# A change to a kernel

A Trainium2 kernel in raw Bass. Each change is traced through the code before it is run; then its result is given, and at the end why.

## The inputs

From the reference program:

~~~python
kernel_name = 'mk_prb_d1_jaxref_r8_6bd542'
~~~

The reference program's inputs, by name, type and shape:

~~~text
L0_attn_x: float32 [8, 512, 128]
L0_attn_delta: float32 [128, 2, 1]
L0_attn_alpha: float32 [128, 2, 1]
L0_attn_beta: float32 [128, 2, 1]
L0_attn_gamma: float32 [128, 2]
L0_attn_omega: float32 [128]
L0_ffn_Wg: float32 [4, 128, 4]
L0_ffn_bg: float32 [4, 4]
L0_ffn_W1: float32 [4, 128, 512]
L0_ffn_b1: float32 [4, 512]
L0_ffn_W2: float32 [4, 512, 128]
L0_ffn_b2: float32 [4, 128]
~~~

## The kernel

This version passes the check below.

~~~python
from contextlib import ExitStack
import concourse.bass as bass
from concourse import mybir
F32 = mybir.dt.float32
F32R = mybir.dt.float32r
I32 = mybir.dt.int32
ALU = mybir.AluOpType
ACT = mybir.ActivationFunctionType
AX_X = mybir.AxisListType.X
def ema_and_routed_ffn_kernel(nc, x, delta, alpha, beta, gamma, omega, Wg, bg, W1, b1, W2, b2, out):
    B, T, H = x.shape
    R, _, E = Wg.shape
    F = W1.shape[2]
    N = delta.shape[1]
    P = 128
    FC = F // P
    STEPS = E * FC
    TILES = T // P
    NTILES = B * TILES
    PAIRS = B // 2
    SLOTS = B * R
    LAG = 3
    ZR = 4
    YR = 2
    TR = 4
    CH = B * T // (SLOTS // 2)
    HALVES = T // CH
    LN_EPS = 1e-05
    RSQRT_MAGIC = 0x5F3759DF
    NEWTON = 3
    EARLY = 2
    PER_SLOT = 2
    INTAKE_SLOTS = (B - EARLY) * TILES // PER_SLOT
    EMA_SCALE = (1.0 / N) ** 0.5
    ROWS = E * FC + E + 1
    assert INTAKE_SLOTS % 2 == 0 and EARLY == 2
    assert H == P and T == 512 and SLOTS % 2 == 0 and HALVES == 2 and STEPS == 16
    HI_ON_DVE = (3, 12)
    GATE_T_AT = 13
    TANH_AT = 12
    EARLY_T_AT = 1
    HI_ON_ACT = [j for j in range(STEPS) if j not in HI_ON_DVE]
    x_v = x.rearrange("b (t p) h -> b p t h", p=P)
    out_v = out.rearrange("b (t p) h -> b p t h", p=P)
    with ExitStack() as ctx:
        def sb(name, shape, dt=F32):
            return ctx.enter_context(nc.sbuf_tensor(name, shape, dt))
        def sem(name):
            return ctx.enter_context(nc.semaphore(name))
        x_tok = sb("x_tok", [P, NTILES, H])
        xn_early = sb("xn_early", [P, EARLY, TILES, H])
        xn_pair = sb("xn_pair", [P, PER_SLOT, H])
        xn_T = sb("xn_T", [P, B * T])
        state = sb("state", [P, B * T])
        attn_T = sb("attn_T", [P, B * T])
        w1_raw = sb("w1_raw", [P, E, F])
        w2_raw = sb("w2_raw", [P, E, FC, H])
        w1_hi = sb("w1_hi", [P, E, F], F32R)
        w1_lo = sb("w1_lo", [P, E, F], F32R)
        w2_hi = sb("w2_hi", [P, E, FC, H], F32R)
        w2_lo = sb("w2_lo", [P, E, FC, H], F32R)
        wg_raw = sb("wg_raw", [P, R, E])
        wg_split = sb("wg_split", [P, R, 2, E], F32R)
        bg_bc = sb("bg_bc", [P, R, E])
        rows = sb("rows", [ROWS, P])
        cols = sb("cols", [P, ROWS])
        cur_hi = sb("cur_hi", [P, 2, T], F32R)
        cur_lo = sb("cur_lo", [P, 2, T], F32R)
        h_hi = sb("h_hi", [P, ZR, T], F32R)
        h_lo = sb("h_lo", [P, ZR, T], F32R)
        lg = sb("lg", [P, TILES, E])
        top1 = sb("top1", [P, TILES])
        beats = sb("beats", [P, TILES, E, E])
        ties = sb("ties", [P, TILES, E, E])
        rank = sb("rank", [P, TILES, E])
        half_sel = sb("half_sel", [P, TILES, E])
        below = sb("below", [P, TILES, E])
        below_sel = sb("below_sel", [P, TILES, E])
        gap = sb("gap", [P, TILES])
        gate_arg = sb("gate_arg", [P, TILES, E])
        gate_tanh = sb("gate_tanh", [P, TILES, E])
        gate_w = sb("gate_w", [P, E, TILES])
        gate_T = sb("gate_T", [E * TILES, P])
        gate_rows = nc.dram_tensor("gate_rows", [E, T], F32, kind="Internal").ap()
        gate_bc = sb("gate_bc", [P, 2, E, T])
        weighted = sb("weighted", [P, TR, T])
        ident = sb("ident", [P, P])
        lower = sb("lower", [P, E, E])
        bn = sb("bn", [P, NTILES, 6])
        mv = sb("mv", [P, NTILES, 2])
        var_eps = sb("var_eps", [P, NTILES])
        half_bits = sb("half_bits", [P, NTILES], I32)
        newton = sb("newton", [P, NTILES])
        rstd = sb("rstd", [P, NTILES])
        ema_in = sb("ema_in", [P, 4, N])
        ema_e = sb("ema_e", [P, 2, N])
        ema_s = sb("ema_s", [P, 2, N])
        ema_pa = sb("ema_pa", [P, N])
        ema_q = sb("ema_q", [P, N])
        ema_c = sb("ema_c", [P, 3, N])
        omega_half = sb("omega_half", [P, 1])
        q_tab = sb("q_tab", [P, N, T])
        zeros = sb("zeros", [P, T])
        ema = sb("ema", [P, N, 1 + CH])
        pre = sb("pre", [P, CH])
        pre_tanh = sb("pre_tanh", [P, CH])
        warm = sb("warm", [P, 1])
        z = ctx.enter_context(nc.psum_tensor("z", [P, ZR, T], F32))
        y = ctx.enter_context(nc.psum_tensor("y", [P, YR, T], F32))
        misc = ctx.enter_context(nc.psum_tensor("misc", [P, 2, T], F32))
        b1_col = cols[:, 0:E * FC]
        b2_col = cols[:, E * FC:E * FC + E]
        omega_col = cols[:, E * FC + E:ROWS]
        x_in = [sem(f"x_in{b}") for b in range(EARLY + 1)]
        w1_in = [sem(f"w1_in{e}") for e in range(E)]
        w2_in = [sem(f"w2_in{e}") for e in range(E)]
        rows_in = sem("rows_in")
        gate_in = sem("gate_in")
        ema_coef_in = sem("ema_coef_in")
        ema_out_in = sem("ema_out_in")
        out_done = sem("out_done")
        consts = sem("consts")
        stats = sem("stats")
        rstd_step = sem("rstd_step")
        xn_ready = sem("xn_ready")
        intake_xn = sem("intake_xn")
        intake_psum = sem("intake_psum")
        intake_T = sem("intake_T")
        intake_state = sem("intake_state")
        xnT_psum = sem("xnT_psum")
        xnT_ready = sem("xnT_ready")
        state_ready = sem("state_ready")
        cols_psum = sem("cols_psum")
        cols_ready = sem("cols_ready")
        w_hi = sem("w_hi")
        w_lo = sem("w_lo")
        wg_ready = sem("wg_ready")
        ema_exp = sem("ema_exp")
        ema_chain = sem("ema_chain")
        q_ready = sem("q_ready")
        z_full = sem("z_full")
        gelu_done = sem("gelu_done")
        hi_act = sem("hi_act")
        hi_dve = sem("hi_dve")
        lo_done = sem("lo_done")
        y_full = sem("y_full")
        combined = sem("combined")
        added = sem("added")
        cur_hi_ready = sem("cur_hi_ready")
        cur_ready = sem("cur_ready")
        lg_psum = sem("lg_psum")
        gate_step = sem("gate_step")
        gap_done = sem("gap_done")
        tanh_done = sem("tanh_done")
        gate_ready = sem("gate_ready")
        gateT_psum = sem("gateT_psum")
        gateT_ready = sem("gateT_ready")
        rows_out = sem("rows_out")
        bc_in = [sem(f"bc_in{e}") for e in range(E)]
        ema_step = sem("ema_step")
        pre_tanh_done = sem("pre_tanh_done")
        final_T = sem("final_T")
        final_psum = sem("final_psum")
        final_ready = sem("final_ready")
        GATE_STEPS = 12
        EMA_STEPS = 7
        def wait(eng, s, value):
            if not isinstance(value, int) or value > 0:
                eng.wait_ge(s, value)
        def block_of(k, parity):
            turn = (k - parity) // 2
            return 2 * (turn // R) + parity, turn % R
        def tokens(b, size=T):
            return bass.ds(b * size, size)
        def intake_tokens(k):
            return bass.ds((EARLY * TILES + PER_SLOT * (k - 1)) * P, PER_SLOT * P)
        def run_slots(eng, slot):
            slot(0, 0, first=True)
            with eng.Fori(0, INTAKE_SLOTS // 2) as i:
                slot(2 * i + 1, 1, intake=True)
                slot(2 * i + 2, 0, intake=True)
            with eng.Fori(INTAKE_SLOTS // 2, SLOTS // 2 - 1) as i:
                slot(2 * i + 1, 1)
                slot(2 * i + 2, 0)
            slot(SLOTS - 1, 1, last=True)
        block = ctx.enter_context(nc.Block())
        @block.sync
        def _(sp):
            def load_x(b):
                sp.dma_start(x_tok[:, b * TILES:(b + 1) * TILES, :], x_v[b]).then_inc(x_in[b], 16)
            def load_w2(e):
                sp.dma_start(w2_raw[:, e], W2[e].rearrange("(c p) h -> p c h", p=P)).then_inc(w2_in[e], 16)
            load_x(0)
            load_w2(0)
            load_x(1)
            for e in range(1, E):
                sp.dma_start(w1_raw[:, e], W1[e]).then_inc(w1_in[e], 16)
                load_w2(e)
            sp.wait_ge(rows_in, 48)
            sp.dma_start(x_tok[:, EARLY * TILES:NTILES, :].rearrange("p (b t) h -> p b t h", t=TILES),
                         x[EARLY:B].rearrange("b (t p) h -> p b t h", p=P)).then_inc(x_in[EARLY], 16)
            count_regs = [sp.alloc_register(f"count{n}") for n in range(4)]
            def broadcast_gate(k, parity):
                counts = (k + 1, 16 * k, E * (k - 1), 16 * (k + 1))
                if not isinstance(k, int):
                    for register, count in zip(count_regs, counts):
                        sp.reg_mov(register, count)
                    counts = [sp.snap(register) for register in count_regs]
                transposed, last_in, used, in_dram = counts
                sp.wait_ge(gateT_ready, transposed)
                if not isinstance(k, int) or k > 0:
                    for e in range(E):
                        sp.wait_ge(bc_in[e], last_in)
                sp.dma_start(gate_rows.rearrange("e (t p) -> (e t) p", p=P), gate_T[:]).then_inc(rows_out, 16)
                if not isinstance(k, int) or k > 1:
                    sp.wait_ge(combined, used)
                sp.wait_ge(rows_out, in_dram)
                for e in range(E):
                    sp.dma_start(gate_bc[:, parity, e, :],
                                 gate_rows[e].partition_broadcast(P)).then_inc(bc_in[e], 16)
            broadcast_gate(0, 0)
            broadcast_gate(1, 1)
            with sp.Fori(1, SLOTS // 2) as i:
                broadcast_gate(2 * i, 0)
                broadcast_gate(2 * i + 1, 1)
            for b in range(B):
                sp.wait_ge(final_ready, b + 1)
                sp.dma_start(out_v[b], x_tok[:, b * TILES:(b + 1) * TILES, :]).then_inc(out_done, 16)
            sp.wait_ge(out_done, 16 * B)
        @block.gpsimd
        def _(pool):
            start_reg = pool.alloc_register("start_reg")
            pool.memset(ident[:], 0.0).then_inc(consts, 1)
            pool.wait_ge(consts, 1)
            pool.affine_select(out=ident[:], in_=ident[:], compare_op=ALU.not_equal, fill=1.0, base=0,
                               pattern=[[-1, P]], channel_multiplier=1).then_inc(consts, 1)
            pool.dma_start(wg_raw[:], Wg.rearrange("r h e -> h r e")).then_inc(gate_in, 16)
            pool.dma_start(bg_bc[:].rearrange("p r e -> p (r e)"),
                           bg.rearrange("r e -> (r e)").partition_broadcast(P)).then_inc(gate_in, 16)
            pool.dma_start(ema_in[:, 2, :], beta.rearrange("d n o -> d (n o)")).then_inc(ema_out_in, 16)
            pool.dma_start(ema_in[:, 3, :], gamma).then_inc(ema_out_in, 16)
            pool.memset(lower[:], 0.0).then_inc(consts, 1)
            pool.wait_ge(consts, 3)
            pool.affine_select(out=lower[:], in_=lower[:], compare_op=ALU.is_ge, fill=1.0, base=0,
                               pattern=[[-1, E], [1, E]], channel_multiplier=0).then_inc(consts, 1)
            pool.memset(zeros[:], 0.0).then_inc(consts, 1)
            def tokens_after_wait(b):
                if isinstance(b, int):
                    return tokens(b)
                pool.reg_mov(start_reg, b * T)
                return bass.ds(pool.snap(start_reg, min_val=0, max_val=(B - 1) * T), T)
            def split_state(k, b, parity):
                pool.wait_ge(cur_hi_ready, k + 1)
                at = tokens_after_wait(b)
                pool.tensor_tensor(cur_lo[:, parity, :], state[:, at],
                                   cur_hi[:, parity, :].bitcast(F32), ALU.subtract).then_inc(cur_ready, 1)
            for e in range(E):
                pool.wait_ge(w_hi, 2 * e + 1)
                pool.tensor_tensor(w1_lo[:, e], w1_raw[:, e], w1_hi[:, e].bitcast(F32),
                                   ALU.subtract).then_inc(w_lo, 1)
                pool.wait_ge(w_hi, 2 * e + 2)
                pool.tensor_tensor(w2_lo[:, e], w2_raw[:, e], w2_hi[:, e].bitcast(F32),
                                   ALU.subtract).then_inc(w_lo, 1)
            def scan_multiplier():
                pool.wait_ge(consts, 5)
                pool.wait_ge(q_ready, 1)
                for n in range(N):
                    pool.tensor_scalar(q_tab[:, n, :], zeros[:], ema_q[:, n:n + 1], None, ALU.add).then_inc(consts, 1)
                pool.wait_ge(consts, 5 + N)
                pool.memset(q_tab[:, :, 0:1], 0.0).then_inc(q_ready, 1)
            def slot(k, parity, first=False, last=False, intake=False):
                b, _ = block_of(k, parity)
                if not first:
                    prev, _ = block_of(k - 1, 1 - parity)
                    pool.wait_ge(combined, E * k)
                    pool.wait_ge(added, E * k - 1)
                    at = tokens_after_wait(prev)
                    pool.tensor_tensor(state[:, at], state[:, at], weighted[:, E - 1, :],
                                       ALU.add).then_inc(added, 1)
                if not last:
                    nxt, _ = block_of(k + 1, 1 - parity)
                    split_state(k + 1, nxt, 1 - parity)
                if first:
                    scan_multiplier()
                for e in range(E - 1):
                    if e == 2 and intake:
                        pool.wait_ge(intake_T, k)
                        pool.reg_mov(start_reg, (EARLY * TILES + PER_SLOT * (k - 1)) * P)
                        at = bass.ds(pool.snap(start_reg, min_val=0, max_val=(B * T - PER_SLOT * P)), PER_SLOT * P)
                        pool.tensor_copy(state[:, at], xn_T[:, at]).then_inc(intake_state, 1)
                    if last and e >= 1:
                        pool.wait_ge(ema_step, EMA_STEPS * HALVES * (B - 1) + 1)
                        for f in range(0, B // 2) if e == 1 else range(B // 2, B - 1):
                            pool.wait_ge(added, E * k)
                            pool.tensor_tensor(state[:, tokens(f)], state[:, tokens(f)], attn_T[:, tokens(f)],
                                               ALU.add).then_inc(final_T, 1)
                    pool.wait_ge(combined, E * k + e + 1)
                    wait(pool, added, E * k + e)
                    at = tokens_after_wait(b)
                    pool.tensor_tensor(state[:, at], state[:, at], weighted[:, e, :],
                                       ALU.add).then_inc(added, 1)
            run_slots(pool, slot)
            pool.wait_ge(ema_step, EMA_STEPS * (SLOTS // 2) + 1)
            pool.wait_ge(added, E * SLOTS - 1)
            pool.tensor_tensor(state[:, tokens(B - 1)], state[:, tokens(B - 1)], attn_T[:, tokens(B - 1)],
                               ALU.add).then_inc(added, 1)
        @block.scalar
        def _(act):
            act.dma_start(w1_raw[:, 0], W1[0]).then_inc(w1_in[0], 16)
            for n, v in enumerate((delta, alpha)):
                act.dma_start(ema_in[:, n, :], v.rearrange("d n o -> d (n o)")).then_inc(ema_coef_in, 16)
            act.dma_start(rows[0:E * FC, :], b1.rearrange("e (c p) -> (e c) p", p=P)).then_inc(rows_in, 16)
            act.dma_start(rows[E * FC:E * FC + E, :], b2).then_inc(rows_in, 16)
            act.dma_start(rows[E * FC + E:ROWS, :], omega.rearrange("(o p) -> o p", o=1)).then_inc(rows_in, 16)
            def split_weights_hi(e):
                act.wait_ge(w1_in[e], 16)
                nc.scalar.copy(w1_hi[:, e], w1_raw[:, e]).then_inc(w_hi, 1)
                act.wait_ge(w2_in[e], 16)
                nc.scalar.copy(w2_hi[:, e], w2_raw[:, e]).then_inc(w_hi, 1)
            def early_T(b):
                act.wait_ge(xnT_psum, b + 1)
                if b == 0:
                    act.wait_ge(cur_ready, 1)
                nc.scalar.copy(xn_T[:, tokens(b)], y[:, b, :]).then_inc(xnT_ready, 1)
                nc.scalar.copy(state[:, tokens(b)], y[:, b, :]).then_inc(state_ready, 1)
            split_weights_hi(0)
            act.wait_ge(ema_coef_in, 16 * 2)
            nc.scalar.activation(ema_e[:], ema_in[:, 0:2, :], ACT.Exp, scale=-1.0).then_inc(ema_exp, 1)
            act.wait_ge(consts, 2)
            nc.scalar.activation(warm[:], ident[:, 0:1], ACT.Gelu_apprx_tanh)
            act.wait_ge(cols_psum, 1)
            nc.scalar.copy(cols[:], misc[:, 0, 0:ROWS]).then_inc(cols_ready, 1)
            split_weights_hi(1)
            early_T(0)
            def gate_tanh_of(k):
                act.wait_ge(gate_step, GATE_STEPS * (k + 1))
                nc.scalar.activation(gate_tanh[:], gate_arg[:], ACT.Tanh).then_inc(tanh_done, 1)
            def slot(k, parity, first=False, last=False, intake=False):
                for j in range(STEPS):
                    act.wait_ge(z_full, STEPS * k + j + 1)
                    nc.scalar.activation(z[:, j % ZR, :], z[:, j % ZR, :], ACT.Gelu_apprx_tanh,
                                         bias=b1_col[:, j:j + 1]).then_inc(gelu_done, 1)
                    if j == 11 and parity == 1:
                        c = (k - 1) // 2
                        act.wait_ge(ema_step, EMA_STEPS * (c + 1))
                        nc.scalar.activation(pre_tanh[:], pre[:], ACT.Tanh).then_inc(pre_tanh_done, 1)
                    if j == TANH_AT and not last:
                        gate_tanh_of(k + 1)
                    if j in HI_ON_ACT:
                        act.wait_ge(gelu_done, STEPS * k + j + 1)
                        nc.scalar.copy(h_hi[:, j % ZR, :], z[:, j % ZR, :]).then_inc(hi_act, 1)
                    if first and j == 0:
                        gate_tanh_of(0)
                    if first and j in (1, 4):
                        split_weights_hi(2 if j < 4 else 3)
                    if first and j == EARLY_T_AT + 1:
                        early_T(1)
            act.wait_ge(cols_ready, 1)
            run_slots(act, slot)
        @block.vector
        def _(dve):
            def ln_stats(b):
                t0 = b * TILES
                def sums():
                    dve.wait_ge(x_in[min(b, EARLY)], 16)
                    for t in range(t0, t0 + TILES):
                        ins = dve.bn_stats(bn[:, t, :], x_tok[:, t, :])
                    ins.then_inc(stats, 1)
                def moments():
                    dve.wait_ge(stats, 2 * b + 1)
                    for t in range(t0, t0 + TILES):
                        ins = dve.bn_aggr(mv[:, t, :], bn[:, t, :])
                    ins.then_inc(stats, 1)
                return [sums, moments]
            def ln_rsqrt(b0, b1, n0):
                at = slice(b0 * TILES, b1 * TILES)
                def add_eps():
                    dve.wait_ge(stats, 2 * b1)
                    dve.tensor_scalar(var_eps[:, at], mv[:, at, 1], LN_EPS, None, ALU.add).then_inc(rstd_step, 1)
                def half():
                    dve.wait_ge(rstd_step, n0 + 1)
                    dve.tensor_scalar(half_bits[:, at], var_eps[:, at].bitcast(I32), 1, None,
                                      ALU.logical_shift_right).then_inc(rstd_step, 1)
                def guess():
                    dve.wait_ge(rstd_step, n0 + 2)
                    dve.tensor_scalar(rstd[:, at].bitcast(I32), half_bits[:, at], -1.0, float(RSQRT_MAGIC),
                                      ALU.mult, ALU.add).then_inc(rstd_step, 1)
                def newton_step(i):
                    n = n0 + 3 + 3 * i
                    def square():
                        dve.wait_ge(rstd_step, n)
                        dve.scalar_tensor_tensor(out=newton[:, at], in0=rstd[:, at], scalar=-0.5, in1=rstd[:, at],
                                                 op0=ALU.mult, op1=ALU.mult).then_inc(rstd_step, 1)
                    def times_var():
                        dve.wait_ge(rstd_step, n + 1)
                        dve.tensor_tensor(newton[:, at], newton[:, at], var_eps[:, at],
                                          ALU.mult).then_inc(rstd_step, 1)
                    def update():
                        dve.wait_ge(rstd_step, n + 2)
                        dve.scalar_tensor_tensor(out=rstd[:, at], in0=newton[:, at], scalar=1.5, in1=rstd[:, at],
                                                 op0=ALU.add, op1=ALU.mult).then_inc(rstd_step, 1)
                    return [square, times_var, update]
                return [add_eps, half, guess] + [op for i in range(NEWTON) for op in newton_step(i)]
            RSQRT_STEPS = 3 + 3 * NEWTON
            def ln_apply(b):
                dve.wait_ge(rstd_step, RSQRT_STEPS * (b + 1))
                for t in range(TILES):
                    n = b * TILES + t
                    ins = dve.tensor_scalar(xn_early[:, b, t, :], x_tok[:, n, :], mv[:, n, 0:1],
                                            rstd[:, n:n + 1], ALU.subtract, ALU.mult)
                ins.then_inc(xn_ready, 1)
            for op in ln_stats(0) + ln_rsqrt(0, 1, 0):
                op()
            ln_apply(0)
            dve.wait_ge(gate_in, 32)
            dve.tensor_copy(wg_split[:, :, 0, :], wg_raw[:]).then_inc(wg_ready, 1)
            dve.wait_ge(wg_ready, 1)
            dve.tensor_tensor(wg_split[:, :, 1, :], wg_raw[:], wg_split[:, :, 0, :].bitcast(F32),
                              ALU.subtract).then_inc(wg_ready, 1)
            dve.wait_ge(xnT_psum, 1)
            dve.tensor_copy(cur_hi[:, 0, :], y[:, 0, :]).then_inc(cur_hi_ready, 1)
            dve.wait_ge(cur_hi_ready, 1)
            dve.tensor_tensor(cur_lo[:, 0, :], y[:, 0, :], cur_hi[:, 0, :].bitcast(F32),
                              ALU.subtract).then_inc(cur_ready, 1)
            def ema_coefficients():
                dve.wait_ge(ema_exp, 1)
                dve.wait_ge(ema_out_in, 32)
                dve.tensor_scalar(ema_s[:], ema_e[:], 1.0, None, ALU.add).then_inc(ema_chain, 1)
                dve.wait_ge(ema_chain, 1)
                dve.reciprocal(ema_e[:], ema_s[:]).then_inc(ema_chain, 1)
                dve.wait_ge(ema_chain, 2)
                dve.tensor_tensor(ema_pa[:], ema_e[:, 0, :], ema_e[:, 1, :], ALU.mult).then_inc(ema_chain, 1)
                dve.wait_ge(ema_chain, 3)
                dve.tensor_scalar(ema_q[:], ema_pa[:], -1.0, 1.0, ALU.mult, ALU.add).then_inc(q_ready, 1)
                dve.tensor_tensor(ema_c[:, 0, :], ema_e[:, 0, :], ema_in[:, 2, :], ALU.mult).then_inc(ema_chain, 1)
                dve.tensor_scalar(ema_c[:, 1, :], ema_in[:, 3, :], EMA_SCALE, 0.5, ALU.mult,
                                  ALU.mult).then_inc(ema_chain, 1)
                dve.wait_ge(ema_chain, 5)
                dve.tensor_tensor(ema_c[:, 2, :], ema_c[:, 0, :], ema_c[:, 1, :], ALU.mult).then_inc(ema_chain, 1)
                dve.wait_ge(cols_ready, 1)
                dve.tensor_scalar(omega_half[:], omega_col, 0.5, None, ALU.mult).then_inc(ema_chain, 1)
            def gate_ops(k, rnd):
                g0 = GATE_STEPS * k
                def logits_a():
                    dve.wait_ge(lg_psum, k + 1)
                    bias = bg_bc[:, bass.ds(rnd, 1), :].broadcast_to([P, TILES, E])
                    dve.tensor_tensor(lg[:], lg_ps[:, :, 0, :], bias, ALU.add).then_inc(gate_step, 1)
                def logits_b():
                    dve.wait_ge(gate_step, g0 + 1)
                    dve.tensor_tensor(lg[:], lg_ps[:, :, 1, :], lg[:], ALU.add).then_inc(gate_step, 1)
                def top():
                    dve.wait_ge(gate_step, g0 + 2)
                    dve.tensor_reduce(top1[:], lg[:], AX_X, ALU.max).then_inc(gate_step, 1)
                def rank_beats():
                    other = lg[:].unsqueeze(2).broadcast_to([P, TILES, E, E])
                    mine = lg[:].unsqueeze(3).broadcast_to([P, TILES, E, E])
                    dve.tensor_tensor(beats[:], other, mine, ALU.is_gt).then_inc(gate_step, 1)
                def rank_ties():
                    other = lg[:].unsqueeze(2).broadcast_to([P, TILES, E, E])
                    mine = lg[:].unsqueeze(3).broadcast_to([P, TILES, E, E])
                    dve.tensor_tensor(ties[:], other, mine, ALU.is_equal).then_inc(gate_step, 1)
                def rank_low_ties():
                    dve.wait_ge(gate_step, g0 + 5)
                    dve.tensor_tensor(ties[:], ties[:], lower[:].unsqueeze(1).broadcast_to([P, TILES, E, E]),
                                      ALU.mult).then_inc(gate_step, 1)
                def rank_all():
                    dve.wait_ge(gate_step, g0 + 6)
                    dve.tensor_tensor(beats[:], beats[:], ties[:], ALU.add).then_inc(gate_step, 1)
                def ranks():
                    dve.wait_ge(gate_step, g0 + 7)
                    dve.tensor_reduce(rank[:], beats[:], AX_X, ALU.add).then_inc(gate_step, 1)
                def distance():
                    dve.tensor_tensor(below[:], lg[:], top1[:].unsqueeze(2).broadcast_to([P, TILES, E]),
                                      ALU.subtract).then_inc(gate_step, 1)
                def selected():
                    dve.wait_ge(gate_step, g0 + 8)
                    dve.tensor_scalar(half_sel[:], rank[:], 2.0, 0.5, ALU.is_lt, ALU.mult).then_inc(gate_step, 1)
                def selected_distance():
                    dve.wait_ge(gate_step, g0 + 10)
                    dve.tensor_tensor(below_sel[:], below[:], half_sel[:], ALU.mult).then_inc(gate_step, 1)
                def distance_of_two():
                    dve.wait_ge(gate_step, g0 + 11)
                    dve.tensor_reduce(gap[:], below_sel[:], AX_X, ALU.add).then_inc(gap_done, 1)
                def softmax_arg():
                    dve.wait_ge(gap_done, k + 1)
                    dve.tensor_tensor(gate_arg[:], below[:], gap[:].unsqueeze(2).broadcast_to([P, TILES, E]),
                                      ALU.subtract).then_inc(gate_step, 1)
                return [[logits_a, logits_b], [top, rank_beats, rank_ties], [rank_low_ties, rank_all],
                        [ranks, distance, selected], [selected_distance, distance_of_two, softmax_arg]]
            def gate_weights(k):
                dve.wait_ge(tanh_done, k + 1)
                dve.scalar_tensor_tensor(out=gate_w[:].rearrange("p e t -> p t e"), in0=gate_tanh[:], scalar=1.0,
                                         in1=half_sel[:], op0=ALU.add, op1=ALU.mult).then_inc(gate_ready, 1)
            def gate_T_copy(k):
                dve.wait_ge(gateT_psum, k + 1)
                wait(dve, rows_out, 16 * k)
                dve.tensor_copy(gate_T[:], misc[0:E * TILES, 0, 0:P]).then_inc(gateT_ready, 1)
            lg_ps = misc[:, 1, 0:TILES * 2 * E].rearrange("p (t s e) -> p t s e", t=TILES, s=2)
            for op in ln_stats(1):
                op()
            dve.wait_ge(consts, 4)
            first_gate = [op for ops in gate_ops(0, 0) for op in ops]
            second_rsqrt = ln_rsqrt(1, 2, RSQRT_STEPS)
            by_turns = [op for pair in zip(first_gate, second_rsqrt) for op in pair]
            by_turns += first_gate[len(second_rsqrt):] + second_rsqrt[len(first_gate):]
            before_slots = 26
            for op in by_turns[:before_slots]:
                op()
            def split_state_hi(k, b, parity):
                dve.tensor_copy(cur_hi[:, parity, :], state[:, tokens(b)]).then_inc(cur_hi_ready, 1)
            def combine(k, e, parity):
                dve.wait_ge(y_full, E * k + e + 1)
                dve.wait_ge(bc_in[e], 16 * (k + 1))
                if e < E - 1 or isinstance(k, int):
                    wait(dve, added, E * k + e + 1 - TR)
                dve.scalar_tensor_tensor(out=weighted[:, e, :], in0=y[:, e % YR, :], scalar=b2_col[:, e:e + 1],
                                         in1=gate_bc[:, parity, e, :], op0=ALU.add,
                                         op1=ALU.mult).then_inc(combined, 1)
            dve.memset(ema[:, :, 0:1], 0.0).then_inc(ema_step, 1)
            def attention(c):
                s0 = EMA_STEPS * c + 1
                chunk = tokens(c, CH)
                half = tokens(c % HALVES, CH)
                def scan(n):
                    def op():
                        dve.wait_ge(q_ready, 2)
                        dve.wait_ge(ema_step, s0)
                        dve.tensor_tensor_scan(ema[:, n, 1:1 + CH], q_tab[:, n, half], xn_T[:, chunk],
                                               ema[:, n, 0:1], ALU.mult, ALU.add).then_inc(ema_step, 1)
                    return op
                def residual():
                    dve.tensor_scalar(pre[:], xn_T[:, chunk], omega_half[:], None, ALU.mult).then_inc(ema_step, 1)
                def carry():
                    dve.wait_ge(ema_step, s0 + 2)
                    dve.tensor_copy(ema[:, :, 0:1], ema[:, :, CH:CH + 1]).then_inc(ema_step, 1)
                def mix(n):
                    def op():
                        dve.wait_ge(ema_step, s0 + 4 + n)
                        dve.scalar_tensor_tensor(out=pre[:], in0=ema[:, n, 1:1 + CH], scalar=ema_c[:, 2, n:n + 1],
                                                 in1=pre[:], op0=ALU.mult, op1=ALU.add).then_inc(ema_step, 1)
                    return op
                def silu():
                    dve.wait_ge(pre_tanh_done, c + 1)
                    dve.scalar_tensor_tensor(out=attn_T[:, chunk], in0=pre_tanh[:], scalar=1.0, in1=pre[:],
                                             op0=ALU.add, op1=ALU.mult).then_inc(ema_step, 1)
                return [[scan(0)], [scan(1)], [residual, carry], [mix(0)], [mix(1)], [silu]]
            def slot(k, parity, first=False, last=False, intake=False):
                extra = {}
                if first:
                    for b in range(EARLY, B):
                        extra.setdefault(b - 1 + b // 2, []).append(ln_stats(b)[0])
                        extra.setdefault(b + b // 2, []).append(ln_stats(b)[1])
                    rsqrt_ops = ln_rsqrt(EARLY, B, RSQRT_STEPS * EARLY)
                    for n in range(4):
                        extra.setdefault(12 + n, []).extend(rsqrt_ops[3 * n:3 * n + 3])
                    extra[0] = by_turns[before_slots:] + [lambda: ln_apply(1)]
                    extra.setdefault(0, []).insert(0, lambda: gate_weights(0))
                    extra.setdefault(1, []).insert(0, lambda: gate_T_copy(0))
                    extra[2].append(ema_coefficients)
                if last:
                    for b in range(B - 1):
                        extra.setdefault(min(10 + b, 15), []).append(lambda b=b: final_add(b))
                if not last:
                    nxt, rnd = block_of(k + 1, 1 - parity)
                    def next_state():
                        if first:
                            dve.wait_ge(state_ready, 2)
                        else:
                            dve.wait_ge(added, E * k)
                            dve.wait_ge(z_full, STEPS * k)
                        split_state_hi(k + 1, nxt, 1 - parity)
                    extra.setdefault(3, []).append(next_state)
                    for n, ops in enumerate(gate_ops(k + 1, rnd)):
                        extra.setdefault(6 + n, []).extend(ops)
                    extra.setdefault(13, []).append(lambda: gate_weights(k + 1))
                    extra.setdefault(15, []).append(lambda: gate_T_copy(k + 1))
                if intake:
                    tile = EARLY * TILES + PER_SLOT * (k - 1)
                    def intake_apply():
                        if parity == 1:
                            dve.wait_ge(rstd_step, RSQRT_STEPS * (EARLY + 1))
                        for t in range(PER_SLOT):
                            ins = dve.tensor_scalar(xn_pair[:, t, :], x_tok[:, bass.ds(tile + t, 1), :],
                                                    mv[:, bass.ds(tile + t, 1), 0], rstd[:, bass.ds(tile + t, 1)],
                                                    ALU.subtract, ALU.mult)
                        ins.then_inc(intake_xn, 1)
                    def intake_copy():
                        dve.wait_ge(intake_psum, k)
                        dve.tensor_scalar(xn_T[:, intake_tokens(k)], misc[:, 1, 0:PER_SLOT * P], 1.0, None,
                                          ALU.mult).then_inc(intake_T, 1)
                    extra.setdefault(4, []).append(intake_apply)
                    extra.setdefault(11, []).append(intake_copy)
                if parity == 1:
                    for j, ops in zip((0, 2, 3, 5, 8, 14), attention((k - 1) // 2)):
                        extra.setdefault(j, []).extend(ops)
                for j in range(STEPS):
                    if j in HI_ON_DVE:
                        dve.wait_ge(gelu_done, STEPS * k + j + 1)
                        dve.tensor_copy(h_hi[:, j % ZR, :], z[:, j % ZR, :]).then_inc(hi_dve, 1)
                        n = HI_ON_DVE.index(j)
                        dve.wait_ge(hi_dve, len(HI_ON_DVE) * k + n + 1)
                    else:
                        dve.wait_ge(hi_act, len(HI_ON_ACT) * k + HI_ON_ACT.index(j) + 1)
                    dve.tensor_tensor(h_lo[:, j % ZR, :], z[:, j % ZR, :], h_hi[:, j % ZR, :].bitcast(F32),
                                      ALU.subtract).then_inc(lo_done, 1)
                    if j == 1 and not first:
                        combine(k - 1, E - 1, 1 - parity)
                    if j % FC == 2 and j > FC:
                        combine(k, j // FC - 1, parity)
                    for op in extra.get(j, []):
                        op()
            def final_add(b):
                dve.wait_ge(final_psum, b + 1)
                xs = x_tok[:, b * TILES:(b + 1) * TILES, :].rearrange("p t h -> p (t h)")
                src = misc[:, b % 2, :] if b < B - 1 else z[:, 0, :]
                dve.tensor_tensor(xs, src, xs, ALU.add).then_inc(final_ready, 1)
            run_slots(dve, slot)
            combine(SLOTS - 1, E - 1, 1)
            dve.wait_ge(combined, E * SLOTS)
            dve.wait_ge(added, E * SLOTS)
            dve.tensor_tensor(state[:, tokens(B - 1)], state[:, tokens(B - 1)], weighted[:, E - 1, :],
                              ALU.add).then_inc(final_T, 1)
            final_add(B - 1)
        @block.tensor
        def _(pe):
            pe.wait_ge(consts, 2)
            def warm_up(count):
                for _ in range(count):
                    pe.transpose(z[:, ZR - 1, 0:P], ident[:], ident[:])
            def early_transpose(b):
                pe.wait_ge(xn_ready, b + 1)
                for t in range(TILES):
                    ins = pe.transpose(y[:, b, t * P:(t + 1) * P], xn_early[:, b, t, :], ident[:])
                ins.then_inc(xnT_psum, 1)
            def intake_transpose(k):
                pe.wait_ge(intake_xn, k)
                pe.wait_ge(gate_step, GATE_STEPS * (k + 1) + 2)
                for t in range(PER_SLOT):
                    ins = pe.transpose(misc[:, 1, t * P:(t + 1) * P], xn_pair[:, t, :], ident[:])
                ins.then_inc(intake_psum, 1)
            def final_transpose(b):
                pe.wait_ge(final_T, b + 1)
                if 2 <= b < B - 1:
                    pe.wait_ge(final_ready, b - 1)
                dst = misc[:, b % 2, :] if b < B - 1 else z[:, 0, :]
                for t in range(TILES):
                    ins = pe.transpose(dst[:, t * P:(t + 1) * P],
                                       state[:, b * T + t * P:b * T + (t + 1) * P], ident[:])
                ins.then_inc(final_psum, 1)
            def logits(k, rnd, parity):
                pe.wait_ge(cur_ready, k + 1)
                if isinstance(k, int) and k == 0:
                    pe.wait_ge(wg_ready, 2)
                for t in range(TILES):
                    w = wg_split[:, bass.ds(rnd, 1), :, :].rearrange("p r s e -> p (r s e)")
                    dst = misc[:, 1, t * 2 * E:(t + 1) * 2 * E]
                    pe.matmul(dst, cur_hi[:, parity, t * P:(t + 1) * P], w, start=True, stop=False)
                    ins = pe.matmul(dst, cur_lo[:, parity, t * P:(t + 1) * P], w, start=False, stop=True)
                ins.then_inc(lg_psum, 1)
            def gate_transpose(k):
                pe.wait_ge(gate_ready, k + 1)
                if isinstance(k, int) and k == 0:
                    pe.wait_ge(cols_ready, 1)
                else:
                    pe.wait_ge(gateT_ready, k)
                pe.transpose(misc[0:E * TILES, 0, 0:P], gate_w[:].rearrange("p e t -> p (e t)"),
                             ident[:]).then_inc(gateT_psum, 1)
            def up(j, parity):
                e, c = divmod(j, FC)
                hi, lo = (w[:, e, c * P:(c + 1) * P] for w in (w1_hi, w1_lo))
                dst = z[:, j % ZR, :]
                pe.matmul(dst, hi, cur_hi[:, parity, :], start=True, stop=False)
                pe.matmul(dst, hi, cur_lo[:, parity, :], start=False, stop=False)
                pe.matmul(dst, lo, cur_hi[:, parity, :], start=False, stop=True).then_inc(z_full, 1)
            def down(k, j):
                e, c = divmod(j, FC)
                pe.wait_ge(lo_done, STEPS * k + j + 1)
                if c == 0:
                    wait(pe, combined, E * k + e + 1 - YR)
                hi, lo = (w[:, e, c, :] for w in (w2_hi, w2_lo))
                dst = y[:, e % YR, :]
                pe.matmul(dst, hi, h_hi[:, j % ZR, :], start=(c == 0), stop=False)
                pe.matmul(dst, hi, h_lo[:, j % ZR, :], start=False, stop=False)
                ins = pe.matmul(dst, lo, h_hi[:, j % ZR, :], start=False, stop=(c == FC - 1))
                if c == FC - 1:
                    ins.then_inc(y_full, 1)
            warm_up(40)
            pe.wait_ge(rows_in, 48)
            pe.transpose(misc[:, 0, 0:ROWS], rows[:], ident[0:ROWS, 0:ROWS]).then_inc(cols_psum, 1)
            early_transpose(0)
            warm_up(8)
            logits(0, 0, 0)
            pe.wait_ge(w_lo, 1)
            for j in range(LAG):
                up(j, 0)
            pe.wait_ge(state_ready, 1)
            def slot(k, parity, first=False, last=False, intake=False):
                for j in range(STEPS):
                    if first and (j + LAG) % FC == 0 and j + LAG < STEPS:
                        pe.wait_ge(w_lo, 2 * ((j + LAG) // FC) + 1)
                    if first and j % FC == 0:
                        pe.wait_ge(w_lo, 2 * (j // FC) + 2)
                    if first and j == FC:
                        pe.wait_ge(state_ready, EARLY)
                    if j + LAG < STEPS:
                        up(j + LAG, parity)
                    elif not last:
                        up(j + LAG - STEPS, 1 - parity)
                    down(k, j)
                    if first and j == EARLY_T_AT:
                        gate_transpose(0)
                        early_transpose(1)
                    if j == 5 and not last:
                        logits(k + 1, block_of(k + 1, 1 - parity)[1], 1 - parity)
                    if j == 7 and intake:
                        intake_transpose(k)
                    if j == GATE_T_AT and not last:
                        gate_transpose(k + 1)
                    if last and j >= 9:
                        final_transpose(j - 9)
            run_slots(pe, slot)
            final_transpose(B - 1)
_INS = ['L0_attn_x', 'L0_attn_delta', 'L0_attn_alpha', 'L0_attn_beta', 'L0_attn_gamma', 'L0_attn_omega',
        'L0_ffn_Wg', 'L0_ffn_bg', 'L0_ffn_W1', 'L0_ffn_b1', 'L0_ffn_W2', 'L0_ffn_b2']
_OUTS = [((8, 512, 128), 'float32')]
def kernel(**inputs):
    import numpy as _np
    import concourse.bacc as _bacc
    from concourse import mybir as _mybir
    from concourse.bass_utils import run_bass_kernel_spmd as _run
    nc = _bacc.Bacc("TRN2", target_bir_lowering=False, num_devices=1)
    arrays, args = {}, []
    for name in _INS:
        a = _np.ascontiguousarray(inputs[name])
        arrays[f"in_{name}_dram"] = a
        args.append(nc.dram_tensor(f"in_{name}_dram", a.shape, _mybir.dt.from_np(a.dtype), kind="ExternalInput").ap())
    for i, (shape, dtype) in enumerate(_OUTS):
        dt = _mybir.dt.from_np(_np.dtype(dtype))
        args.append(nc.dram_tensor(f"out_{i}_dram", shape, dt, kind="ExternalOutput").ap())
    ema_and_routed_ffn_kernel(nc, *args)
    r = _run(nc, [arrays], core_ids=[0])
    got = tuple(r.results[0][f"out_{i}_dram"] for i in range(len(_OUTS)))
    return got[0]
~~~

## The check

Each version is built for the chip and then run in the instruction-level simulator with its race detector on. The run must end, and the outputs must be finite and agree with the reference within bounds. A version can fail by a data race, a semaphore race, a deadlock, NaN or inf, wrong values, a read of memory that it has not written, or a refusal by the build. The simulator fills memory that was never written with NaN and refuses most reads of bytes that still belong to an earlier tile.

## Change 1, to the kernel above

~~~diff
--- before.py
+++ after.py
@@ -349,9 +349,9 @@
                     if j in HI_ON_ACT:
                         act.wait_ge(gelu_done, STEPS * k + j + 1)
                         nc.scalar.copy(h_hi[:, j % ZR, :], z[:, j % ZR, :]).then_inc(hi_act, 1)
-                    if first and j == 0:
+                    if first and j == 1:
                         gate_tanh_of(0)
-                    if first and j in (1, 4):
+                    if first and j in (2, 4):
                         split_weights_hi(2 if j < 4 else 3)
                     if first and j == EARLY_T_AT + 1:
                         early_T(1)
@@ -503,7 +503,7 @@
             second_rsqrt = ln_rsqrt(1, 2, RSQRT_STEPS)
             by_turns = [op for pair in zip(first_gate, second_rsqrt) for op in pair]
             by_turns += first_gate[len(second_rsqrt):] + second_rsqrt[len(first_gate):]
-            before_slots = 26
+            before_slots = 14
             for op in by_turns[:before_slots]:
                 op()
             def split_state_hi(k, b, parity):
@@ -554,8 +554,8 @@
                     for n in range(4):
                         extra.setdefault(12 + n, []).extend(rsqrt_ops[3 * n:3 * n + 3])
                     extra[0] = by_turns[before_slots:] + [lambda: ln_apply(1)]
-                    extra.setdefault(0, []).insert(0, lambda: gate_weights(0))
-                    extra.setdefault(1, []).insert(0, lambda: gate_T_copy(0))
+                    extra.setdefault(1, []).insert(0, lambda: gate_weights(0))
+                    extra.setdefault(2, []).insert(0, lambda: gate_T_copy(0))
                     extra[2].append(ema_coefficients)
                 if last:
                     for b in range(B - 1):
~~~

### Trace

1. The hunks.
 - ACT slot, first only: `gate_tanh_of(0)` moves from j=0 to j=1, and `split_weights_hi(2)` from j=1 to j=2. Touches gate_arg, gate_tanh, w1_hi/w2_hi, `gate_step`, `tanh_done`, `w_hi`.
 - DVE: `before_slots` goes 26 to 14, so the tail of `by_turns` runs in slot 0. Touches lg, rank, half_sel, gate_arg, rstd, `gate_step`, `gap_done`, `rstd_step`.
 - DVE slot 0: `gate_weights(0)` moves to j=1 and `gate_T_copy(0)` to j=2. Touches gate_w, gate_T, misc bank 0.

2. Length of `by_turns`: gate_ops gives 2+3+2+3+3 = 13 ops and ln_rsqrt gives 3+9 = 12, so 25. The old slice of 26 took all of them. The new slice takes seven pairs: gate ops logits_a to rank_all, and rsqrt add_eps to the first op of the second Newton step. The remaining 11 enter `extra[0]`, followed by `ln_apply(1)`. Order on DVE is kept and nothing is dropped or doubled.

3. Are the dict slots present? ln_stats for b=2 lands at keys 2 and 3, so `extra[2].append` finds a list. `extra[0]` is assigned. `extra[1]` becomes [gate_weights(0)], and `extra[2]` becomes [gate_T_copy(0), sums(2), ema_coefficients]. No KeyError arises.

4. Can ACT stall DVE at j=0 or 1? DVE at j=0 needs `hi_act` 1, which ACT issues in j=0 with no gate wait there now. DVE then runs the tail: seven gate ops before the slots made `gate_step` 7; ranks, distance, selected, selected_distance make 11; distance_of_two raises `gap_done`; softmax_arg makes 12. Then `ln_apply(1)` needs `rstd_step` 24, reached by 12 earlier and 12 here. ACT at j=1 does gelu and the hi copy (`hi_act` 2) before `gate_tanh_of(0)`, so DVE's j=1 wait for `hi_act` 2 cannot depend on the tanh. No cycle.

5. Can PE form a cycle? At j=0 PE issues up(3) and down(0), needing `lo_done` 1, which DVE raises before its extras. At j=1 it waits `w_lo` 3 (from split 1, before the slots), issues up(4), and down(1) needs `lo_done` 2, raised by DVE in j=1 before gate_weights. `gate_transpose(0)` then needs `gate_ready` 1: gate_weights waits `tanh_done` 1, from ACT j=1, which needs `gate_step` 12 from DVE j=0. Then `early_transpose(1)` needs `xn_ready` 2, from DVE j=0. Every wait points backwards.

6. gate_T_copy at DVE j=2: h_lo needs `hi_act` 3, which ACT gives in j=2 from `z_full` 3 (issued before the slots), ahead of its split and `early_T(1)`. Then `gateT_psum` 1 comes from PE j=1. ACT's `early_T(1)` needs `xnT_psum` 2, also PE j=1. DVE's next_state at j=3 needs `state_ready` 2 from that. It closes.

7. Does the late split 2 starve the PE? PE needs `w_lo` 5 at j=5; Pool makes it after `w_hi` 5. ACT reaches it in j=2. Within j=2 split precedes `early_T(1)`, and neither waits on PE beyond j=1. Split 3 at ACT j=4 needs `z_full` 5, up(4), issued at PE j=1. Pool then splits state for slot 1, needing `cur_hi_ready` 2 from DVE j=3, before PE's logits(1) at j=5. `w_hi` increments keep their order, so Pool's counts still name the same tensors.

8. Data hazards. logits_a and logits_b, the only readers of misc bank 1, remain before the slots; PE next writes that bank at j=5 through `cur_ready` 2, behind DVE's j=3 `cur_hi_ready`. gate_transpose(0) writes misc bank 0 with `cols_ready` 1 waited for; DVE reads it behind `gateT_psum`. Only at j=13 does PE write it again, behind `gateT_ready` 1. The next write of gate_tanh (ACT j=12) waits `gate_step` 24, issued by DVE long after gate_weights(0) at j=1; half_sel is rewritten only from DVE j=9.

9. Read-after-write inside the split list: each op keeps its own semaphore wait, so the Trainium skill's warning that the DVE drain does not protect a same-engine read-after-write is met. y bank 1 is rewritten by down(4) after PE waits `state_ready` 2, behind both ACT copies. The z bank reuse lines are unaltered.

10. Does the sync queue tolerate the later gate? broadcast_gate(0) waits `gateT_ready` 1 from DVE j=2; combine(0,0) at j=6 waits `bc_in` 16. The x loads and weights are queued ahead, so nothing earlier depends on it.

11. Weighing: no fault was found. The riskiest move is the tanh wait at ACT j=1, closed by the hi copy preceding it and by `extra[0]` holding softmax_arg. The forecast is a pass, with a delay at most.

Verdict before the run: it passes the check (chance of passing: 93 in 100).

### Result

The version passed the check.

## Why change 1 passed

A near version deadlocked:

~~~text
DeadlockException: Deadlock detected!
simulate(): machine quiescent with 40 timeline(s) still parked — deadlock:
  core 0 I-1306: parked on SemWait { wait: SyncWait { sync_type: semaphore, id: 148, ant_name: Some("tanh_done"), wait_mode: sem_ge_imm, wait_value: Some(1), wait_reg: None }, receive_overhead_ns: 7 }
  core 0 I-197: parked on SemWait { wait: SyncWait { sync_type: semaphore, id: 129, ant_name: Some("w_hi"), wait_mode: sem_ge_imm, wait_value: Some(5), wait_reg: None }, receive_overhead_ns: 35 }
[cut]
~~~

From that version to this one:

~~~diff
--- before.py
+++ after.py
@@ -350,5 +350,5 @@
                         act.wait_ge(gelu_done, STEPS * k + j + 1)
                         nc.scalar.copy(h_hi[:, j % ZR, :], z[:, j % ZR, :]).then_inc(hi_act, 1)
-                    if first and j == 0:
+                    if first and j == 1:
                         gate_tanh_of(0)
                     if first and j in (2, 4):
@@ -504,5 +504,5 @@
             by_turns = [op for pair in zip(first_gate, second_rsqrt) for op in pair]
             by_turns += first_gate[len(second_rsqrt):] + second_rsqrt[len(first_gate):]
-            before_slots = 18
+            before_slots = 14
             for op in by_turns[:before_slots]:
                 op()
@@ -555,5 +555,5 @@
                         extra.setdefault(12 + n, []).extend(rsqrt_ops[3 * n:3 * n + 3])
                     extra[0] = by_turns[before_slots:] + [lambda: ln_apply(1)]
-                    extra.setdefault(0, []).insert(0, lambda: gate_weights(0))
+                    extra.setdefault(1, []).insert(0, lambda: gate_weights(0))
                     extra.setdefault(2, []).insert(0, lambda: gate_T_copy(0))
                     extra[2].append(ema_coefficients)
~~~

The likeliest break was the gate handshake in slot 0. ACT's `gate_tanh_of(0)` waits for `gate_step` 12, and DVE's `gate_weights(0)` waits for `tanh_done` 1. With `before_slots = 14`, seven of the 13 gate ops run before the slots. The other six, `softmax_arg` last, are in `extra[0]`. `extra.setdefault(1, []).insert(0, lambda: gate_weights(0))` puts the tanh wait one step later, so `gate_step` reaches 12 first. ACT copies `h_hi` for j=1 before its tanh, so DVE reaches its j=1 extras.

The near version kept `gate_weights(0)` at `extra.setdefault(0, []).insert(0, ...)`, in front of the tail. With `before_slots = 18`, nine gate ops had run, `gate_step` stood at 9, and `selected`, `selected_distance`, `distance_of_two` and `softmax_arg` were queued behind the wait. DVE waited for the tanh, and the tanh for DVE. The message's `tanh_done` wait for 1 is that wait. Its `w_hi` wait for 5 is likely Pool, starved because ACT never reached `split_weights_hi(2)`.

The rule comes from the code: an in-order queue must not wait for a result that needs an op queued later on it. Neither 14 in place of 18 nor the tanh's move to j=1 breaks this cycle alone (not run): ACT's j=0 copy already preceded the tanh.

On a chip. No chip run of this version is shown, and a pass in the simulator leaves that open.

The trace in hindsight. The forecast was right. Step 4 decided it: `softmax_arg` in `extra[0]` comes before the tanh wait.

Step 4, "12 here": the second rsqrt chain has 12 ops, but seven run before the slots and five in j=0, so `rstd_step` goes from 19 to 24 there.

Step 8, "the only readers of misc bank 1": `intake_copy`, `final_add` calls 1, 3 and 5 and later logits also read it; the slot-0 ordering given still holds.

Step 9, "each op keeps its own semaphore wait": `rank_beats`, `rank_ties` and `distance` have none; waits of earlier DVE ops, in `top` and `ranks`, cover them.

The pass settles steps 4 to 7 and 10 for the simulator: no deadlock.

To carry over. When part of an op list is moved later on an engine's queue, check that each wait on another engine's answer still comes after the op that the other engine needs first.
